# A change to a kernel

A Trainium2 kernel in raw Bass. Each change is traced through the code before it is run; then its result is given, and at the end why.

## The inputs

From the reference program:

~~~python
kernel_name = 'mk_seq_postln_d1_jaxref_r4_360aa1'
_drawn_inputs = setup_inputs
def setup_inputs(seed: int=0):
    np.random.seed(seed)
    _w = jnp.asarray
    def _L0_attn_setup():
        import math
        import jax, jax.numpy as jnp
        import numpy as np
        EPS_SUM = 1e-07
        EPS_NORM = 1e-12
        def _l2norm(x, axis):
            n = jnp.sqrt(jnp.sum(x * x, axis=axis, keepdims=True))
            return x / jnp.maximum(n, EPS_NORM)
        key = jax.random.key(seed)
        ks = jax.random.split(key, 5)
        b, N, C = (4, 1024, 256)
        x = jax.random.normal(ks[0], (b, N, C), dtype=jnp.float32)
        Wqkv = jax.random.normal(ks[1], (C, 3 * C), dtype=jnp.float32) / math.sqrt(C)
        bqkv = jax.random.normal(ks[2], (3 * C,), dtype=jnp.float32) * 0.01
        Wln = jax.random.normal(ks[3], (C, C), dtype=jnp.float32) / math.sqrt(C)
        bln = jax.random.normal(ks[4], (C,), dtype=jnp.float32) * 0.01
        return {'x': x, 'Wqkv': Wqkv, 'bqkv': bqkv, 'Wln': Wln, 'bln': bln}
    _L0_attn_in = _L0_attn_setup()
    def _L0_ffn_setup():
        import jax, jax.numpy as jnp
        import numpy as np
        B, S, D = (4, 1024, 256)
        E, H = (16, 128)
        key = jax.random.key(seed)
        k0, k1, k2, k3 = jax.random.split(key, 4)
        std = 1.0 / np.sqrt(D)
        input_tensor = jax.random.normal(k0, (B, S, D), dtype=jnp.float32)
        expert_sel = jax.random.normal(k1, (E, D), dtype=jnp.float32) * std
        keys = jax.random.normal(k2, (E, D, H), dtype=jnp.float32) * std
        values = jax.random.normal(k3, (E, H, D), dtype=jnp.float32) * (1.0 / np.sqrt(E * H))
        return {'input_tensor': input_tensor, 'expert_sel': expert_sel, 'keys': keys, 'values': values}
    _L0_ffn_in = _L0_ffn_setup()
    _d = {'L0_attn_x': _L0_attn_in['x'], 'L0_attn_Wqkv': _L0_attn_in['Wqkv'], 'L0_attn_bqkv': _L0_attn_in['bqkv'], 'L0_attn_Wln': _L0_attn_in['Wln'], 'L0_attn_bln': _L0_attn_in['bln'], 'L0_ffn_expert_sel': _L0_ffn_in['expert_sel'], 'L0_ffn_keys': _L0_ffn_in['keys'], 'L0_ffn_values': _L0_ffn_in['values']}
    _x0 = _d['L0_attn_x']
    _d['L0_attn_x'] = jax.random.normal(jax.random.fold_in(jax.random.key(seed), 1), (8, 1024, 256), dtype=_x0.dtype)
    del _x0
    return _d
def setup_inputs(seed=0):
    import zlib
    import numpy as np
    out = dict(_drawn_inputs(seed))
    spreads = {}
    factors = {'L0_attn_bln': 8.0}
    for name, (base, spread) in spreads.items():
        noise = np.random.default_rng([zlib.crc32(name.encode()), seed]).standard_normal(out[name].shape)
        drawn = base * np.exp(spread * noise) if base else spread * noise
        out[name] = jnp.asarray(drawn.astype(out[name].dtype))
    for name, factor in factors.items():
        out[name] = (out[name] * factor).astype(out[name].dtype)
    return out
~~~

## The kernel

This version passes the check below. Parts that the changes do not touch are left out, as marked.

~~~python
from contextlib import ExitStack
import concourse.bass as bass
from concourse import mybir
F32 = mybir.dt.float32
F32R = mybir.dt.float32r
ALU = mybir.AluOpType
ACT = mybir.ActivationFunctionType
AX_X = mybir.AxisListType.X
P = 128
B, N, C = 8, 1024, 256
E, H = 16, 128
M = C // P
T = N // P
GT = 4
GN = GT * P
G = T // GT
STEPS = G * E
LAG = 1
# ... lines 19 to 25 left out
LOOP = dict(
    plan={
# ... lines 28 to 36 left out
    split_xT={4: 0, 8: 1},
    split_x={5: 0, 10: 1, 13: 2, 16: 3},
    bias_x={9: 0, 14: 1, 28: 2, 29: 3},
    scale_q={19: (0,), 20: (1,), 21: (2, 3), 30: (4, 5), 31: (6, 7)},
    gpsimd_xT=(), gpsimd_x=())
FIRST = dict(
    plan={
        7: [("QK", 0)], 8: [("QK", 1)], 9: [("QK", 2), ("GG", 0)], 10: [("QK", 3), ("GG", 1)],
        11: [("QK", 4), ("GG", 2)], 12: [("QK", 5), ("GG", 3)], 13: [("QK", 6), ("GG", 4)],
        14: [("QK", 7), ("GG", 5)], 15: [("GG", 6), ("GG", 7)], 16: [("KS", 0), ("QT", 0)],
        17: [("KV", 0), ("QT", 1)], 18: [("Y", 0)], 19: [("Y", 1), ("XT", 0)], 20: [("Y", 2), ("XT", 1)],
        21: [("Y", 3), ("XT", 2)], 22: [("XT", 3)], 23: [("LG", 0)],
    },
# ... lines 50 to 58 stand in the diff
    if kind in ("Y", "XT"):
        return int(a < GT)
    if kind == "QT":
        return int(a < T // 4)
    if kind == "LG":
# ... lines 64 to 70 stand in the diff
        if kind == "OT":
            g = 0 if s >= E else -1
            if 0 <= G * it + g < G * B:
                out.append((kind, a, g))
        elif 0 <= it + batch_offset(kind, a) < B:
            out.append((kind, a, batch_offset(kind, a)))
    return out
def ring_uses():
    return [(it, s, kind, a, off) for it in range(-1, B + 1) for s in range(STEPS)
            if not (it < 0 and s < FIRST_STEP) for kind, a, off in stages(it, s) if kind in RING_KINDS]
RING = ring_uses()
RING_AT = {u[:4]: n for n, u in enumerate(RING)}
def build_program(nc, x, xT, wqk, wvT, wln, b_qk, b_v, b_ln, esel, keys, values, ident_in, out):
    with ExitStack() as ctx:
# ... lines 85 to 88 left out
        def sem(name):
            return ctx.enter_context(nc.semaphore(name))
# ... lines 91 to 95 left out
        qk_bias = sb("qk_bias", [P, 2 * C])
# ... lines 97 to 103 left out
        xT_h, xT_l = sb("xT_h", [P, G, M, GN], F32R), sb("xT_l", [P, G, M, GN], F32R)
        x_h, x_l = sb("x_h", [P, 2, C], F32R), sb("x_l", [P, 2, C], F32R)
        qk = sb("qk", [P, 2 * C])
        q2 = sb("q2", [P, T, C])
# ... lines 108 to 110 left out
        k2, k4 = sb("k2", [P, 2, C]), sb("k4", [P, C])
        k_sum, k_sum_eps, k_scale = (sb(n, [P, 2]) for n in ("k_sum", "k_sum_eps", "k_scale"))
        k2_h, k2_l = sb("k2_h", [P, 2, C], F32R), sb("k2_l", [P, 2, C], F32R)
        k2_total, k4_total = sb("k2_total", [P, C]), sb("k4_total", [P, C])
# ... lines 115 to 128 left out
        gated = sb("gated", [P, GN])
        gated_h, gated_l = sb("gated_h", [P, 2, GN], F32R), sb("gated_l", [P, 2, GN], F32R)
        oT = sb("oT", [P, M, GN])
        z = sb("z", [P, 2, 2, C])
        z_stats, z_mv = sb("z_stats", [P, 2, 2, 6]), sb("z_mv", [P, 2, 2, 2])
        z_std, z_rstd, z_shift = (sb(n, [P, 2, 2]) for n in ("z_std", "z_rstd", "z_shift"))
        w_stage = [oT[:].rearrange("p a n -> p (a n)"), z[:].rearrange("p a t c -> p (a t c)")]
        wqk_raw = x1[:, 0:4, :].rearrange("p (m a) c -> p m a c", m=M)
# ... lines 137 to 147 left out
        up_bank = [bank("up_bank0"), bank("up_bank1")]
        down_bank = [bank("down_bank0"), bank("down_bank1")]
        qk_bank, g_bank = bank("qk_bank"), bank("g_bank")
        ring_bank = [bank("ring_bank0"), bank("ring_bank1")]
        (w_qk_in, w_v_in, w_ln_in, bias_in, small_in) = map(sem, (
            "w_qk_in", "w_v_in", "w_ln_in", "bias_in", "small_in"))
        piece_in = [sem("piece_in0"), sem("piece_in1")]
        piece_hi, piece_lo = sem("piece_hi"), sem("piece_lo")
        (constants_set, wqk_summed, wqk_mean_set, wqk_hi, wqk_lo, bias_summed, bias_mean_set, qk_bias_set,
         bv_spread, wvl_made, wvl_hi, wvl_lo, esel_hi, esel_lo, bvl_made, bvl_copied, out_bias_set) = map(sem, (
# ... lines 158 to 160 left out
        x_in, xT_in = [sem("x_in0"), sem("x_in1")], sem("xT_in")
        xT_hi, xT_lo = sem("xT_hi"), sem("xT_lo")
        x_hi, x_lo, x_biased = map(sem, ("x_hi", "x_lo", "x_biased"))
        (qk_projected, qk_biased, q_squared, k_squared, q_fourth, k_eps, k_scaled, k_hi, k_fourth, k_lo,
         k_summed, k4_summed, g_added) = map(sem, (
             "qk_projected", "qk_biased", "q_squared", "k_squared", "q_fourth", "k_eps", "k_scaled",
             "k_hi", "k_fourth", "k_lo", "k_summed", "k4_summed", "g_added"))
        (q_lifted, q_rooted, q_floored, q_max, q_scale_set, g_hi, g_lo, cols_summed, cols_copied,
         cols_rooted, cols_inverted, kv_projected, cols_scaled) = map(sem, (
             "q_lifted", "q_rooted", "q_floored", "q_max", "q_scale_set", "g_hi", "g_lo", "cols_summed",
             "cols_copied", "cols_rooted", "cols_inverted", "kv_projected", "cols_scaled"))
        kv_summed, kv_hi, kv_lo = map(sem, ("kv_summed", "kv_hi", "kv_lo"))
        q_scaled = sem("q_scaled")
        q_transposed, qT_hi, qT_lo = map(sem, ("q_transposed", "qT_hi", "qT_lo"))
        (y_projected, y_added, y_stated, y_aggregated, y_rooted, y_inverted, x1_made, x1_transposed,
         x1T_hi, x1T_lo) = map(sem, (
             "y_projected", "y_added", "y_stated", "y_aggregated", "y_rooted", "y_inverted", "x1_made",
             "x1_transposed", "x1T_hi", "x1T_lo"))
        logits_made, logits_low, logits_summed, sel_made = map(sem, (
            "logits_made", "logits_low", "logits_summed", "sel_made"))
# ... lines 181 to 186 stand in the diff
            "z_shift_made", "out_made"))
        stored = [sem("stored0"), sem("stored1")]
        stood = sem("stood")
        def tile(b, t):
            return b * T + (t + 1)
        def pair(b, p):
            return b * (T // 2) + (p + 1)
        def half(b, h):
            return b * G + (h + 1)
        def out_pair(it, goff, p):
            return it * (2 * G) + (goff * 2 + p + 1)
        def at_least(eng, sm, count):
            if not isinstance(count, int) or count > 0:
                eng.wait_ge(sm, count)
# ... lines 201 to 220 left out
        def planned(it, s, kinds):
            return [(k, a, off) for k, a, off in stages(it if isinstance(it, int) else 1, s) if k in kinds]
        def transposed_first(planned_stages):
            return sorted(planned_stages, key=lambda stage: stage[0] != "XT")
        def has(it, off, lo=0):
            return not isinstance(it, int) or lo <= it + off < B
        def run(eng, step):
            for s in range(FIRST_STEP, STEPS):
                step(-1, s)
            for s in range(STEPS):
                step(0, s)
            with eng.Fori(1, B - 1) as it:
                for s in range(STEPS):
                    step(it, s)
            for s in range(STEPS):
                step(B - 1, s)
            for s in range(LAST_STEPS):
# ... lines 238 to 243 stand in the diff
            return it * STEPS + (s - lag)
        x_dram = x.rearrange("b (p t) c -> b p t c", t=T)
        out_dram = out.rearrange("b (p t) c -> b p t c", t=T)
        keys_flat = [keys_h[:].rearrange("p e m h -> p (e m h)"), keys_l[:].rearrange("p e m h -> p (e m h)")]
# ... lines 248 to 251 left out
        def first_group(it, g):
            return isinstance(it, int) and it == 0 and g == 0
        block = ctx.enter_context(nc.Block())
        @block.sync
        def _(sp):
            def load_half(it, h):
                at_least(sp, xT_lo, half(it + 1, h) - 1)
                sp.dma_start(xT_raw[:], xT[it + 1, :, h]).then_inc(xT_in, 16)
                at_least(sp, y_added, tile(it, GT * h + GT - 1))
                sp.dma_start(x_raw[:, GT * h:GT * h + GT],
                             x_dram[it + 1, :, GT * h:GT * h + GT]).then_inc(x_in[h], 16)
            def load_piece(i):
                src = (keys, values)[i % 2]
# ... lines 265 to 271 stand in the diff
                sp.dma_start(out_dram[b, :, t:t + 2], z[:, p]).then_inc(stored[p], 16)
            def move_rows(it, off, g):
                stand_at(sp, sel_made, half(it + off, g))
# ... lines 275 to 282 stand in the diff
            sp.dma_start(wln_raw, wln).then_inc(w_ln_in, 16)
            for dst, src in ((bln_raw, b_ln.partition_broadcast(P)), (bv_col[:], b_v), (esel_raw[:], esel),
                             (ident[:], ident_in)):
                sp.dma_start(dst, src).then_inc(small_in, 16)
# ... lines 287 to 289 left out
            def step(it, s):
                if isinstance(it, int) and (it, s) in PIECE_LOADS:
                    i = 2 + PIECE_LOADS.index((it, s))
                    sp.wait_ge(piece_lo, i - 1)
# ... lines 294 to 304 left out
            for p in range(2):
                sp.wait_ge(stored[p], 16 * G * B)
        @block.gpsimd
        def _(pool):
# ... lines 309 to 312 left out
            def weights_lo(i):
                pool.wait_ge(piece_hi, i + 1)
                nc.gpsimd.tensor_tensor(piece(i, 1), w_stage[i % 2], piece(i, 0).bitcast(F32),
                                        ALU.subtract).then_inc(piece_lo, 1)
            for s in range(FIRST_STEP, STEPS):
                if FIRST["split_x"].get(s - 1) in FIRST["gpsimd_x"]:
                    i = FIRST["split_x"][s - 1]
                    pool.wait_ge(x_hi, i + 1)
                    nc.gpsimd.tensor_tensor(x_l[:], x_raw[:, 2 * i:2 * i + 2], x_h[:].bitcast(F32),
                                            ALU.subtract).then_inc(x_lo, 1)
                if FIRST["split_xT"].get(s - 1) in FIRST["gpsimd_xT"]:
                    h = FIRST["split_xT"][s - 1]
# ... lines 325 to 330 stand in the diff
                for e in range(E):
                    stand_at(pool, gate_applied, grp * E + (e - 1))
                    i, j = divmod(e, 4)
# ... lines 334 to 341 left out
                    if isinstance(grp, int) and grp == 0 and (0, e - 2) in PIECE_STEPS:
# ... lines 343 to 351 left out
        def _(act):
            def copy(dst, src, **kw):
                return nc.scalar.activation(dst, src, ACT.Copy, **kw)
            def wqk_split_hi():
                act.wait_ge(wqk_mean_set, 1)
                for i in range(2 * M):
                    nc.scalar.activation(wqk_hi_flat[:, i], wqk_flat[:, i], ACT.Identity,
                                         bias=minus_mean[:, i:i + 1]).then_inc(wqk_hi, 1)
            def wvl_esel_hi():
                act.wait_ge(wvl_made, 1)
                copy(wvl_h[:].rearrange("p m c -> p (m c)"), down_bank[0][:]).then_inc(wvl_hi, 1)
                act.wait_ge(constants_set, 4)
                act.wait_ge(small_in, 64)
                copy(esel_hl[:, :, 0:E], esel_raw[:])
                copy(esel_h[:, :, 0:E], esel_raw[:]).then_inc(esel_hi, 1)
# ... lines 367 to 369 left out
            def split_hi(it, s):
                sch = schedule(it)
                if s in sch["split_xT"] and has(it, 1):
                    h = sch["split_xT"][s]
                    at_least(act, xT_in, (it + 1) * (16 * G) + 16 * (h + 1))
                    at_least(act, y_projected, tile(it, GT * h + GT - 1))
                    copy(xT_h[:, h], xT_raw[:]).then_inc(xT_hi, 1)
                if s in sch["split_x"] and has(it, 1):
                    i = sch["split_x"][s]
# ... lines 379 to 396 stand in the diff
                act.wait_ge(k_scaled, n)
                at_least(act, g_added, n - 2)
                at_least(act, kv_projected, b)
                copy(k2_h[:, t % 2], k2[:, t % 2], scale=k_scale[:, t % 2:t % 2 + 1]).then_inc(k_hi, 1)
                at_least(act, k4_summed, n - 1)
                nc.scalar.activation(k4[:], k2[:, t % 2], ACT.Square,
                                     scale=k_scale[:, t % 2:t % 2 + 1]).then_inc(k_fourth, 1)
            def early(it, s):
                for kind, t, off in planned(it, s - 1, ("QK", "KS", "LG")):
                    if kind == "LG":
                        act.wait_ge(logits_summed, half(it + off, t))
                        nc.scalar.activation(sel[:], sel[:], ACT.Sigmoid).then_inc(sel_made, 1)
                    elif kind == "QK":
                        k_normalised_hi(it + off, t)
                        if t == T - 1:
                            act.wait_ge(q_lifted, it + off + 1)
                            nc.scalar.activation(q_root[:], q4_lifted[:], ACT.Sqrt).then_inc(q_rooted, 1)
                    else:
                        act.wait_ge(cols_copied, it + off + 1)
                        nc.scalar.activation(col_norm[:], col_sums[:, 0:M], ACT.Sqrt).then_inc(cols_rooted, 1)
            def late(it, s):
# ... lines 418 to 431 stand in the diff
                    elif kind == "KV":
                        for m in range(M):
                            act.wait_ge(kv_summed, b * M + m + 1)
                            act.wait_ge(cols_scaled, b + 1)
                            at_least(act, y_projected, b * T)
                            copy(kvw_h[:, m], kvw[:, m], scale=col_scale[:, m, 0:1]).then_inc(kv_hi, 1)
                    elif kind == "QT":
                        act.wait_ge(q_transposed, pair(b, a))
                        at_least(act, y_projected, tile(b, 2 * a - 3))
                        copy(qT_h[:, a % 2].rearrange("p t m n -> p (t m n)"),
                             ring_of(it, s, kind, a)[:]).then_inc(qT_hi, 1)
                    elif kind == "Y":
# ... lines 444 to 453 left out
                    elif kind == "LG":
                        act.wait_ge(logits_made, half(b, a))
                        for j in range(4):
                            at_least(act, rows_in[j], b * (16 * G) + 16 * a)
                        at_least(act, sel_spread, b * STEPS + a * E - (E - 1))
                        copy(sel[:], ring_of(it, s, kind, a)[LOW:LOW + E, :]).then_inc(logits_low, 1)
                    elif kind == "OT":
                        n = out_pair(it, off, a)
                        act.wait_ge(z_aggregated, 2 * n)
                        nc.scalar.activation(z_std[:, a], z_mv[:, a, :, 1], ACT.Sqrt,
                                             bias=eps_ln[:]).then_inc(z_rooted, 1)
            def step(it, s):
                early(it, s)
                if step_exists(it, s):
                    f = step_no(it, s)
                    act.wait_ge(gate_applied, f + 1)
# ... lines 470 to 493 stand in the diff
        def _(dve):
            V = nc.vector
            def wqk_split_lo():
                dve.wait_ge(w_qk_in, 16)
                V.tensor_reduce(minus_mean[:], wqk_flat, AX_X, ALU.add).then_inc(wqk_summed, 1)
                dve.wait_ge(wqk_summed, 1)
                V.tensor_scalar(minus_mean[:], minus_mean[:], -1.0 / C, None, ALU.mult).then_inc(wqk_mean_set, 1)
                dve.wait_ge(wqk_mean_set, 1)
                for i in range(2 * M):
                    dve.wait_ge(wqk_hi, i + 1)
# ... lines 504 to 509 stand in the diff
                V.tensor_scalar(bias_mean[:], bias_mean[:], 1.0 / C, None, ALU.mult).then_inc(bias_mean_set, 1)
                dve.wait_ge(bias_mean_set, 1)
                for a in range(2):
                    V.tensor_scalar(qk_bias[:, a * C:(a + 1) * C], bqk_raw[:, a], bias_mean[:, a:a + 1],
                                    None, ALU.subtract).then_inc(qk_bias_set, 1)
            def spread_bv():
# ... lines 516 to 518 left out
                for m in range(M):
                    V.tensor_scalar(bv_wide[:, m], ones[:], bv_col[:, m:m + 1], None,
                                    ALU.mult).then_inc(bv_spread, 1)
            def wvl_esel_lo():
                dve.wait_ge(wvl_hi, 1)
                V.tensor_tensor(wvl_l[:].rearrange("p m c -> p (m c)"), down_bank[0][:],
                                wvl_h[:].bitcast(F32).rearrange("p m c -> p (m c)"),
                                ALU.subtract).then_inc(wvl_lo, 1)
                dve.wait_ge(bvl_made, 1)
                V.tensor_copy(bvl[:], down_bank[1][:, 0:C]).then_inc(bvl_copied, 1)
                dve.wait_ge(bvl_copied, 1)
                V.tensor_tensor(out_bias[:], bvl[:], bln_raw, ALU.add).then_inc(out_bias_set, 1)
                dve.wait_ge(esel_hi, 1)
                V.tensor_tensor(esel_hl[:, :, LOW:LOW + E], esel_raw[:], esel_h[:, :, 0:E].bitcast(F32),
                                ALU.subtract).then_inc(esel_lo, 1)
                dve.wait_ge(out_bias_set, 1)
            def split_lo(it, s):
                sch = schedule(it)
                if s - 1 in sch["split_xT"] and has(it, 1) and sch["split_xT"][s - 1] not in sch["gpsimd_xT"]:
                    h = sch["split_xT"][s - 1]
                    dve.wait_ge(xT_hi, half(it + 1, h))
                    V.tensor_tensor(xT_l[:, h], xT_raw[:], xT_h[:, h].bitcast(F32),
                                    ALU.subtract).then_inc(xT_lo, 1)
                if s - 1 in sch["split_x"] and has(it, 1) and sch["split_x"][s - 1] not in sch["gpsimd_x"]:
                    i = sch["split_x"][s - 1]
                    pair_x = x_raw[:, 2 * i:2 * i + 2]
                    dve.wait_ge(x_hi, pair(it + 1, i))
                    V.tensor_tensor(x_l[:], pair_x, x_h[:].bitcast(F32), ALU.subtract).then_inc(x_lo, 1)
                if s in sch["bias_x"] and has(it, 1):
                    i = sch["bias_x"][s]
                    pair_x = x_raw[:, 2 * i:2 * i + 2]
# ... lines 550 to 555 stand in the diff
                for kind, a, off in transposed_first(
                        planned(it, s - 1, ("QK", "GG", "KS", "KV", "QT", "Y", "XT", "OT"))):
                    b = it + off
                    if kind == "QK":
                        dve.wait_ge(k_squared, tile(b, a))
                        V.tensor_scalar(k_sum_eps[:, a % 2:a % 2 + 1], k_sum[:, a % 2:a % 2 + 1], EPS_SUM,
                                        None, ALU.add).then_inc(k_eps, 1)
                        dve.wait_ge(k_eps, tile(b, a))
                        V.reciprocal(k_scale[:, a % 2:a % 2 + 1],
                                     k_sum_eps[:, a % 2:a % 2 + 1]).then_inc(k_scaled, 1)
                        if a == T - 1:
                            dve.wait_ge(q_fourth, tile(b, a))
                            V.tensor_scalar(q4_lifted[:], q4_sum[:], LIFT * LIFT, 1e-30, ALU.mult,
                                            ALU.max).then_inc(q_lifted, 1)
                            V.tensor_scalar(q_floor[:], q_sum[:], EPS_SUM, EPS_NORM * LIFT, ALU.add,
                                            ALU.mult).then_inc(q_floored, 1)
                    elif kind == "GG" and a == T - 1:
                        dve.wait_ge(g_hi, b + 1)
                        V.tensor_tensor(gT_l[:].rearrange("p m c -> p (m c)"), g_bank[:],
                                        gT_h[:].bitcast(F32).rearrange("p m c -> p (m c)"),
                                        ALU.subtract).then_inc(g_lo, 1)
                    elif kind == "KS":
# ... lines 578 to 580 left out
                        V.tensor_scalar(col_scale[:], col_scale[:], float(N) ** -0.5, None,
                                        ALU.mult).then_inc(cols_scaled, 1)
                    elif kind == "KV":
                        for m in range(M):
                            dve.wait_ge(kv_hi, b * M + m + 1)
                            V.scalar_tensor_tensor(out=kvw_l[:, m], in0=kvw[:, m], scalar=col_scale[:, m, 0:1],
                                                   in1=kvw_h[:, m].bitcast(F32), op0=ALU.mult,
                                                   op1=ALU.subtract).then_inc(kv_lo, 1)
                    elif kind == "QT":
                        dve.wait_ge(qT_hi, pair(b, a))
                        V.tensor_tensor(qT_l[:, a % 2].rearrange("p t m n -> p (t m n)"),
                                        ring_of(it, s - 1, kind, a)[:],
                                        qT_h[:, a % 2].bitcast(F32).rearrange("p t m n -> p (t m n)"),
                                        ALU.subtract).then_inc(qT_lo, 1)
                    elif kind == "Y":
# ... lines 596 to 599 left out
                        layer_norm(x1[:, a], y[:, a % 2], y_mv[:, a % 2],
                                   y_rstd[:, a % 2:a % 2 + 1]).then_inc(x1_made, 1)
                    elif kind == "XT":
                        g, i = divmod(a, GT)
                        dve.wait_ge(x1T_hi, tile(b, a))
                        V.tensor_tensor(x1T_l[:, g, :, i * P:(i + 1) * P],
                                        ring_of(it, s - 1, kind, a)[:, 0:C].rearrange("p (m n) -> p m n", m=M),
                                        x1T_h[:, g, :, i * P:(i + 1) * P].bitcast(F32),
                                        ALU.subtract).then_inc(x1T_lo, 1)
                    elif kind == "OT":
                        n = out_pair(it, off, a)
                        dve.wait_ge(z_rooted, n)
                        V.reciprocal(z_rstd[:, a], z_std[:, a]).then_inc(z_inverted, 1)
                        dve.wait_ge(z_inverted, n)
# ... lines 614 to 631 stand in the diff
                                        ALU.mult).then_inc(k_summed, 1)
                    else:
# ... lines 634 to 643 stand in the diff
                        b = it + off
                        dve.wait_ge(q_rooted, b + 1)
                        dve.wait_ge(q_floored, b + 1)
                        V.tensor_tensor(q_root[:], q_root[:], q_floor[:], ALU.max).then_inc(q_max, 1)
                        dve.wait_ge(q_max, b + 1)
                        V.reciprocal(q_scale[:], q_root[:]).then_inc(q_scale_set, 1)
                for kind, a, off in planned(it, s, ("KS", "KV", "Y", "LG", "OT")):
                    b = it + off
# ... lines 652 to 658 left out
                    elif kind == "KV":
                        dve.wait_ge(kv_projected, b + 1)
                        dve.wait_ge(cols_copied, b + 1)
                        for m in range(M):
                            V.scalar_tensor_tensor(out=kvw[:, m], in0=bvl[:], scalar=col_sums[:, M + m, 0:1],
                                                   in1=ring_of(it, s, kind, a)[:, m * C:(m + 1) * C],
                                                   op0=ALU.mult, op1=ALU.add).then_inc(kv_summed, 1)
                    elif kind == "LG":
                        dve.wait_ge(logits_low, half(b, a))
                        V.tensor_tensor(sel[:], ring_of(it, s, kind, a)[0:E, :], sel[:],
                                        ALU.add).then_inc(logits_summed, 1)
                    elif kind == "Y":
# ... lines 671 to 673 left out
                        V.tensor_tensor(y[:, a % 2], ring_of(it, s, kind, a)[:, 0:C], x_raw[:, a],
                                        ALU.add).then_inc(y_added, 1)
# ... lines 676 to 679 left out
                    elif kind == "OT":
                        n = out_pair(it, off, a)
                        t = GT * (off % G) + 2 * a
                        dve.wait_ge(o_transposed, n)
                        at_least(dve, stored[a], it * (16 * G) + off * 16)
                        if isinstance(it, int) and it == 0:
                            dve.wait_ge(piece_lo, WPIECES)
                        V.tensor_tensor(z[:, a].rearrange("p t c -> p (t c)"), ring_of(it, s, kind, a)[:],
                                        x1[:, t:t + 2].rearrange("p t c -> p (t c)"),
                                        ALU.add).then_inc(z_added, 1)
# ... lines 690 to 692 left out
                        for i in range(2):
                            stand_at(dve, z_stated, 2 * n - 1 + i)
                            V.bn_aggr(z_mv[:, a, i], z_stats[:, a, i]).then_inc(z_aggregated, 1)
                if s in schedule(it)["scale_q"] and has(it, 1):
                    for t in schedule(it)["scale_q"][s]:
                        dve.wait_ge(q_scale_set, it + 2)
# ... lines 699 to 711 stand in the diff
                    dve.wait_ge(up_made, f + 1)
                    dve.wait_ge(sel_spread, f + 1)
                    at_least(dve, gated_lo, f)
# ... lines 715 to 720 stand in the diff
                    V.tensor_tensor(gated_l[:, s % 2], gated[:],
                                    gated_h[:, s % 2].bitcast(F32), ALU.subtract).then_inc(gated_lo, 1)
            run(dve, step)
        @block.tensor
        def _(pe):
            mm = nc.tensor.matmul
            def product(dst, pairs, start, stop=True, **kw):
                n = 3 * len(pairs)
                i = 0
                for (lh, ll), (rh, rl) in pairs:
                    for lhs, rhs in ((lh, rh), (lh, rl), (ll, rh)):
                        last = mm(dst, lhs, rhs, start=start and i == 0, stop=stop and i == n - 1, **kw)
                        i += 1
                return last
            def both(hi, lo, *index):
                return hi[index], lo[index]
            def make_wvl():
                pe.wait_ge(w_v_in, 16)
                pe.wait_ge(w_ln_in, 16)
                for c in range(M):
                    for m in range(M):
                        last = mm(down_bank[0][:, c * C:(c + 1) * C], wvT_raw[:, m, c * P:(c + 1) * P],
                                  wln_raw[:, m], start=(m == 0), stop=(m == M - 1))
                last.then_inc(wvl_made, 1)
                pe.wait_ge(bv_spread, M)
                for m in range(M):
                    last = mm(down_bank[1][:, 0:C], bv_wide[:, m], wln_raw[:, m], start=(m == 0),
                              stop=(m == M - 1))
                last.then_inc(bvl_made, 1)
            pe.wait_ge(wqk_lo, 2 * M)
            ALL = slice(None)
            def layer1(it, s):
                for kind, a, off in planned(it, s, ("QK", "GG", "KS", "KV", "QT", "Y", "XT", "LG", "OT")):
                    b = it + off
                    if kind in RING_KINDS:
                        bk, read, count = ring_place(it, s, kind, a)
                        if read is not None:
                            at_least(pe, read, count)
# ... lines 759 to 766 stand in the diff
                        pe.wait_ge(k_lo, tile(b, a))
                        pe.wait_ge(x_lo, pair(b, a // 2))
                        if a == 0:
                            at_least(pe, g_lo, b)
                        for m in range(M):
                            last = product(g_bank[:, m * C:(m + 1) * C],
                                           [(both(x_h, x_l, ALL, a % 2, slice(m * P, (m + 1) * P)),
                                             both(k2_h, k2_l, ALL, a % 2, ALL))],
                                           start=(a == 0 and m == 0), stop=(a == T - 1),
                                           skip_group_check=True)
                        last.then_inc(g_added, 1)
                    elif kind == "KS":
                        pe.wait_ge(k_summed, tile(b, T - 1))
                        pe.wait_ge(k4_summed, tile(b, T - 1))
                        for i, total in enumerate((k4_total, k2_total)):
                            for m in range(M):
                                j = 2 * (i * M + m)
                                last = mm(bk[:, j:j + 2], total[:, m * P:(m + 1) * P], ones[:, 0:2],
                                          start=True, stop=True)
# ... lines 786 to 791 stand in the diff
                                             both(wvl_h, wvl_l, ALL, m, ALL)) for m in range(M)], start=True)
                        last.then_inc(kv_projected, 1)
                    elif kind == "QT":
                        pe.wait_ge(q_scaled, tile(b, 2 * a + 1))
                        for i in range(2):
                            for m in range(M):
                                j = (i * M + m) * P
                                last = nc.tensor.transpose(bk[:, j:j + P], q2[:, 2 * a + i, m * P:(m + 1) * P],
                                                           ident[:])
                        last.then_inc(q_transposed, 1)
                    elif kind == "Y":
# ... lines 803 to 805 left out
                        product(bk[:, 0:C],
                                [(both(xT_h, xT_l, ALL, h, m, slice(i * P, (i + 1) * P)),
                                  both(wvl_h, wvl_l, ALL, m, ALL)) for m in range(M)] +
                                [(both(qT_h, qT_l, ALL, (a // 2) % 2, a % 2, m, ALL),
                                  both(kvw_h, kvw_l, ALL, m, ALL)) for m in range(M)],
                                start=True).then_inc(y_projected, 1)
                    elif kind == "XT":
                        pe.wait_ge(x1_made, tile(b, a))
                        for m in range(M):
                            last = nc.tensor.transpose(bk[:, m * P:(m + 1) * P], x1[:, a, m * P:(m + 1) * P],
                                                       ident[:])
# ... lines 817 to 822 stand in the diff
                        last.then_inc(logits_made, 1)
                    elif kind == "OT":
                        n = out_pair(it, off, a)
                        pe.wait_ge(o_copied, n - a - 1 + M)
                        for i in range(2):
                            for m in range(M):
                                j = (i * M + m) * P
                                t = 2 * a + i
                                last = nc.tensor.transpose(bk[:, j:j + P], oT[:, m, t * P:(t + 1) * P], ident[:])
                        last.then_inc(o_transposed, 1)
            def step(it, s):
                if step_exists(it, s):
                    g, e = divmod(s, E)
# ... lines 836 to 838 left out
                    if first_group(it, g) and e % (E // 4) == 0:
                        pe.wait_ge(piece_lo, 2 * (e // 4) + 1)
                    at_least(pe, gate_applied, f - 1)
                    product(up_bank[s % 2][:], [(both(keys_h, keys_l, ALL, e, m, ALL),
# ... lines 843 to 854 stand in the diff
                    grp = 2 * it + (s - LAG) // E
                    pe.wait_ge(gated_lo, f + 1)
                    if first_group(it, (s - LAG) // E) and e % (E // 4) == 0:
                        pe.wait_ge(piece_lo, 2 * (e // 4) + 2)
                    if e == 0:
# ... lines 860 to 865 stand in the diff
                    last.then_inc(down_made, 1)
            run(pe, step)
def kernel(**inputs):
# ... lines 869 to 900 left out
~~~

## The check

Each version is built for the chip and then run in the instruction-level simulator with its race detector on. The run must end, and the outputs must be finite and agree with the reference within bounds. A version can fail by a data race, a semaphore race, a deadlock, NaN or inf, wrong values, a read of memory that it has not written, or a refusal by the build. The simulator fills memory that was never written with NaN and refuses most reads of bytes that still belong to an earlier tile.

## Change 1, to the kernel above

~~~diff
--- before.py
+++ after.py
@@ -50,9 +50,12 @@
     split_xT={4: 0, 9: 1}, split_x={5: 0, 9: 1, 11: 2, 13: 3}, bias_x={17: 0, 18: 1, 25: 2, 26: 3},
     scale_q={15: (0, 1), 16: (2, 3), 24: (4, 5, 6, 7)},
     gpsimd_xT=(), gpsimd_x=())
+LAST = dict(plan={1: [("OT", 0), ("OT", 1)]}, split_xT={}, split_x={}, bias_x={}, scale_q={},
+            gpsimd_xT=(), gpsimd_x=())
+LAST_STEPS = 3
 RING_KINDS = ("QT", "Y", "XT", "LG", "OT", "KS", "KV")
 FIRST_STEP = min(FIRST["split_xT"])
-LAST_STEPS = max(s for s, todo in LOOP["plan"].items() if s < E and any(k == "OT" for k, _ in todo)) + 2
+SETUP_STEPS = (6, 8, 9, 10)
 PIECE_STEPS = ((-1, 9), (-1, 12), (-1, 15), (-1, 17), (0, 1), (0, 3), (0, 5), (0, 7))
 PIECE_LOADS = ((-1, 14), (-1, 15), (-1, 17), (-1, 18), (0, 2), (0, 3))
 def batch_offset(kind, a):
@@ -64,7 +67,9 @@
         return 1 - a
     return 1
 def schedule(it):
-    return FIRST if isinstance(it, int) and it < 0 else LOOP
+    if isinstance(it, int) and (it < 0 or it == B):
+        return FIRST if it < 0 else LAST
+    return LOOP
 def stages(it, s):
     out = []
     for kind, a in schedule(it)["plan"].get(s, ()):
@@ -181,6 +186,8 @@
         rows_in = [sem("rows_in%d" % j) for j in range(4)]
         sel_spread, up_made, gate_applied, gated_hi, gated_lo, down_made = map(sem, (
             "sel_spread", "up_made", "gate_applied", "gated_hi", "gated_lo", "down_made"))
+        last_out_made = sem("last_out_made")
+        last_half_made = sem("last_half_made")
         o_copied = sem("o_copied")
         (o_transposed, z_added, z_stated, z_aggregated, z_rooted, z_inverted, z_shift_made, out_made) = map(sem, (
             "o_transposed", "z_added", "z_stated", "z_aggregated", "z_rooted", "z_inverted",
@@ -238,6 +245,14 @@
                 step(B, s)
         def it_is(it, s, first):
             return isinstance(it, int) and it < 0 and s == first
+        def first_iteration(it):
+            return isinstance(it, int) and it < 0
+        def qk_bank_of(it, t):
+            return up_bank[1] if first_iteration(it) and t % 2 else qk_bank
+        def qk_of(it, t):
+            return gated if first_iteration(it) and t % 2 else qk
+        def last_iteration(it):
+            return isinstance(it, int) and it == B
         def step_exists(it, s, lag=0):
             return not isinstance(it, int) or 0 <= it * STEPS + s - lag < B * STEPS
         def step_no(it, s, lag=0):
@@ -265,7 +280,11 @@
                 sp.dma_start(w_stage[i % 2], src[:, (i // 2) * WPIECE:(i // 2 + 1) * WPIECE]
                              ).then_inc(piece_in[i % 2], 16)
             def store_pair(it, goff, p):
-                at_least(sp, out_made, 2 * out_pair(it, goff, p))
+                if last_iteration(it):
+                    sp.wait_ge(out_made, 2 * out_pair(it, goff, -1) + p + 1)
+                    sp.wait_ge(last_out_made, p + 1)
+                else:
+                    at_least(sp, out_made, 2 * out_pair(it, goff, p))
                 g = goff % G
                 b = it + (goff - g) // G
                 t = GT * g + 2 * p
@@ -275,8 +294,8 @@
                 at_least(sp, sel_spread, (it + off) * STEPS + g * E)
                 for j in (1, 2, 3, 0):
                     sp.dma_start(sel_rows[0:P:32, j], sel[j:E:4, :]).then_inc(rows_in[j], 16)
+            sp.dma_start(wqk_raw, wqk).then_inc(w_qk_in, 16)
             sp.dma_start(xT_raw[:], xT[0, :, 0]).then_inc(xT_in, 16)
-            sp.dma_start(wqk_raw, wqk).then_inc(w_qk_in, 16)
             sp.dma_start(bqk_raw, b_qk.partition_broadcast(P)).then_inc(bias_in, 16)
             sp.dma_start(x_raw[:, 0:GT], x_dram[0, :, 0:GT]).then_inc(x_in[0], 16)
             sp.dma_start(wvT_raw, wvT).then_inc(w_v_in, 16)
@@ -325,6 +344,11 @@
                     pool.wait_ge(xT_hi, h + 1)
                     nc.gpsimd.tensor_tensor(xT_l[:, h], xT_raw[:], xT_h[:, h].bitcast(F32),
                                             ALU.subtract).then_inc(xT_lo, 1)
+                for kind, t, off in planned(-1, s - 1, ("QK",)):
+                    if t > 0:
+                        pool.wait_ge(k_fourth, tile(0, t))
+                        pool.wait_ge(k4_summed, tile(0, t - 1))
+                        nc.gpsimd.tensor_tensor(k4_total[:], k4_total[:], k4[:], ALU.add).then_inc(k4_summed, 1)
                 if (-1, s) in PIECE_STEPS:
                     weights_lo(PIECE_STEPS.index((-1, s)))
             def spread_group(grp):
@@ -379,18 +403,19 @@
                     at_least(act, x_in[i // 2], (it + 1) * 16 + 16)
                     at_least(act, g_added, tile(it + 1, 2 * i - 1))
                     copy(x_h[:], x_raw[:, 2 * i:2 * i + 2]).then_inc(x_hi, 1)
-            def squares(b, t):
+            def squares(it, b, t):
                 n = tile(b, t)
+                room = qk_of(it, t)
                 act.wait_ge(qk_biased, n)
                 at_least(act, q_transposed, pair(b - 1, t // 2))
                 at_least(act, q_scale_set, b)
-                nc.scalar.activation(q2[:, t], qk[:, 0:C], ACT.Square,
+                nc.scalar.activation(q2[:, t], room[:, 0:C], ACT.Square,
                                      accum_out=q_sum[:, t:t + 1]).then_inc(q_squared, 1)
                 at_least(act, k_summed, n - 2)
-                nc.scalar.activation(k2[:, t % 2], qk[:, C:2 * C], ACT.Square,
+                nc.scalar.activation(k2[:, t % 2], room[:, C:2 * C], ACT.Square,
                                      accum_out=k_sum[:, t % 2:t % 2 + 1]).then_inc(k_squared, 1)
                 act.wait_ge(q_squared, n)
-                nc.scalar.activation(qk[:, 0:C], q2[:, t], ACT.Square,
+                nc.scalar.activation(room[:, 0:C], q2[:, t], ACT.Square,
                                      accum_out=q4_sum[:, t:t + 1]).then_inc(q_fourth, 1)
             def k_normalised_hi(b, t):
                 n = tile(b, t)
@@ -418,14 +443,14 @@
                 for kind, a, off in planned(it, s - 1, ("OT",)):
                     n = out_pair(it, off, a)
                     act.wait_ge(z_shift_made, n)
-                    for i in range(2):
+                    for i in range(2 if not last_iteration(it) else 1):
                         nc.scalar.activation(z[:, a, i], z[:, a, i], ACT.Identity, bias=z_shift[:, a, i:i + 1],
                                              scale=z_rstd[:, a, i:i + 1]).then_inc(out_made, 1)
                 for kind, a, off in transposed_first(
                         planned(it, s, ("QK", "GG", "KV", "QT", "Y", "XT", "LG", "OT"))):
                     b = it + off
                     if kind == "QK":
-                        squares(b, a)
+                        squares(it, b, a)
                     elif kind == "GG" and a == T - 1:
                         act.wait_ge(g_added, tile(b, a))
                         copy(gT_h[:].rearrange("p m c -> p (m c)"), g_bank[:]).then_inc(g_hi, 1)
@@ -470,24 +495,27 @@
                     at_least(act, down_made, f - 1)
                     copy(gated_h[:, s % 2], gated[:]).then_inc(gated_hi, 1)
                 late(it, s)
+                if it_is(it, s, 4):
+                    wqk_split_hi()
                 split_hi(it, s)
                 if it_is(it, s, 22):
                     act.wait_ge(constants_set, 4)
                     nc.scalar.activation(table_ahead[:], eps_ln[:], ACT.Sigmoid)
-                if it_is(it, s, 4):
-                    wqk_split_hi()
-                if it_is(it, s, 9):
+                if it_is(it, s, SETUP_STEPS[2]):
                     wvl_esel_hi()
                 if isinstance(it, int) and (it, s) in PIECE_STEPS:
                     weights_hi(PIECE_STEPS.index((it, s)))
                 if (s - LAG) % E == E - 1 and step_exists(it, s, LAG):
                     f = step_no(it, s, LAG)
                     grp = 2 * it + ((s - LAG) // E)
-                    act.wait_ge(down_made, f + 1)
+                    if last_iteration(it):
+                        act.wait_ge(last_half_made, 1)
+                    else:
+                        act.wait_ge(down_made, f + 1)
                     at_least(act, o_transposed, 2 * grp)
                     if first_group(it, (s - LAG) // E):
                         act.wait_ge(piece_lo, WPIECES)
-                    for m in range(M):
+                    for m in range(M if not last_iteration(it) else 1):
                         copy(oT[:, m], down_bank[m][:]).then_inc(o_copied, 1)
             run(act, step)
         @block.vector
@@ -504,6 +532,7 @@
                     V.scalar_tensor_tensor(out=wqk_lo_flat[:, i], in0=wqk_flat[:, i], scalar=minus_mean[:, i:i + 1],
                                            in1=wqk_hi_flat[:, i].bitcast(F32), op0=ALU.add,
                                            op1=ALU.subtract).then_inc(wqk_lo, 1)
+            def centre_qk_bias():
                 dve.wait_ge(bias_in, 16)
                 V.tensor_reduce(bias_mean[:], bqk_raw, AX_X, ALU.add).then_inc(bias_summed, 1)
                 dve.wait_ge(bias_summed, 1)
@@ -550,6 +579,11 @@
                     dve.wait_ge(x_lo, pair(it + 1, i))
                     V.tensor_tensor(pair_x, pair_x, out_bias[:].unsqueeze(1).broadcast_to((P, 2, C)),
                                     ALU.add).then_inc(x_biased, 1)
+            def add_qk_bias(it, s):
+                for kind, t, off in planned(it, s, ("QK",)):
+                    dve.wait_ge(qk_projected, tile(it + off, t))
+                    at_least(dve, q_fourth, tile(it + off, t) - (2 if first_iteration(it) else 1))
+                    V.tensor_tensor(qk_of(it, t)[:], qk_bank_of(it, t)[:], qk_bias[:], ALU.add).then_inc(qk_biased, 1)
             def layer_norm(dst, src, mv, rstd):
                 return V.tensor_scalar(dst, src, mv[:, 0:1], rstd, ALU.subtract, ALU.mult)
             def early(it, s):
@@ -614,18 +648,16 @@
                         V.scalar_tensor_tensor(out=z_shift[:, a], in0=z_mv[:, a, :, 0], scalar=-1.0,
                                                in1=z_rstd[:, a], op0=ALU.mult, op1=ALU.mult
                                                ).then_inc(z_shift_made, 1)
+                        if last_iteration(it):
+                            layer_norm(z[:, a, 1], z[:, a, 1], z_mv[:, a, 1],
+                                       z_rstd[:, a, 1:2]).then_inc(last_out_made, 1)
             def late(it, s):
-                for kind, a, off in planned(it, s, ("QK",)):
-                    dve.wait_ge(qk_projected, tile(it + off, a))
-                    at_least(dve, q_fourth, tile(it + off, a) - 1)
-                    V.tensor_tensor(qk[:], qk_bank[:], qk_bias[:], ALU.add).then_inc(qk_biased, 1)
+                if not first_iteration(it):
+                    add_qk_bias(it, s)
                 for kind, a, off in planned(it, s - 1, ("QK",)):
                     n = tile(it + off, a)
                     p = a % 2
-                    dve.wait_ge(k_hi, n)
-                    V.scalar_tensor_tensor(out=k2_l[:, p], in0=k2[:, p], scalar=k_scale[:, p:p + 1],
-                                           in1=k2_h[:, p].bitcast(F32), op0=ALU.mult,
-                                           op1=ALU.subtract).then_inc(k_lo, 1)
+                    dve.wait_ge(k_scaled, n)
                     if a == 0:
                         at_least(dve, cols_summed, it + off)
                         V.tensor_scalar(k2_total[:], k2[:, p], k_scale[:, p:p + 1], None,
@@ -634,10 +666,17 @@
                         dve.wait_ge(k_summed, n - 1)
                         V.scalar_tensor_tensor(out=k2_total[:], in0=k2[:, p], scalar=k_scale[:, p:p + 1],
                                                in1=k2_total[:], op0=ALU.mult, op1=ALU.add).then_inc(k_summed, 1)
-                    dve.wait_ge(k_fourth, n)
-                    if a == 0:
+                    dve.wait_ge(k_hi, n)
+                    V.scalar_tensor_tensor(out=k2_l[:, p], in0=k2[:, p], scalar=k_scale[:, p:p + 1],
+                                           in1=k2_h[:, p].bitcast(F32), op0=ALU.mult,
+                                           op1=ALU.subtract).then_inc(k_lo, 1)
+                    if first_iteration(it) and a > 0:
+                        pass
+                    elif a == 0:
+                        dve.wait_ge(k_fourth, n)
                         V.tensor_copy(k4_total[:], k4[:]).then_inc(k4_summed, 1)
                     else:
+                        dve.wait_ge(k_fourth, n)
                         dve.wait_ge(k4_summed, n - 1)
                         V.tensor_tensor(k4_total[:], k4_total[:], k4[:], ALU.add).then_inc(k4_summed, 1)
                     if a == T - 1:
@@ -699,13 +738,17 @@
                         V.tensor_scalar(q2[:, t], q2[:, t], q_scale[:, t:t + 1], LIFT, ALU.mult,
                                         ALU.mult).then_inc(q_scaled, 1)
             def step(it, s):
+                if first_iteration(it):
+                    add_qk_bias(it, s)
                 early(it, s)
+                if it_is(it, s, 5):
+                    wqk_split_lo()
                 split_lo(it, s)
                 if it_is(it, s, 5):
-                    wqk_split_lo()
-                if it_is(it, s, 6):
+                    centre_qk_bias()
+                if it_is(it, s, SETUP_STEPS[0]):
                     spread_bv()
-                if it_is(it, s, 10):
+                if it_is(it, s, SETUP_STEPS[3]):
                     wvl_esel_lo()
                 if step_exists(it, s):
                     f = step_no(it, s)
@@ -715,6 +758,10 @@
                     V.scalar_tensor_tensor(out=gated[:], in0=up_bank[s % 2][:], scalar=0.0,
                                            in1=sel_all[:, s % 2], op0=ALU.max,
                                            op1=ALU.mult).then_inc(gate_applied, 1)
+                if last_iteration(it) and s == LAG - 1:
+                    dve.wait_ge(down_made, B * STEPS)
+                    at_least(dve, o_transposed, 2 * (G * B - 1))
+                    V.tensor_copy(oT[:, 1], down_bank[1][:]).then_inc(o_copied, 1)
                 late(it, s)
                 if step_exists(it, s):
                     dve.wait_ge(gated_hi, f + 1)
@@ -759,8 +806,8 @@
                     if kind == "QK":
                         h, i = divmod(a, GT)
                         pe.wait_ge(xT_lo, half(b, h))
-                        at_least(pe, qk_biased, tile(b, a) - 1)
-                        product(qk_bank[:], [(both(xT_h, xT_l, ALL, h, m, slice(i * P, (i + 1) * P)),
+                        at_least(pe, qk_biased, tile(b, a) - (2 if first_iteration(it) else 1))
+                        product(qk_bank_of(it, a)[:], [(both(xT_h, xT_l, ALL, h, m, slice(i * P, (i + 1) * P)),
                                               both(wqk_h, wqk_l, ALL, m, ALL)) for m in range(M)],
                                 start=True).then_inc(qk_projected, 1)
                     elif kind == "GG":
@@ -786,6 +833,9 @@
                         last.then_inc(cols_summed, 1)
                     elif kind == "KV":
                         pe.wait_ge(g_lo, b + 1)
+                        if first_iteration(it):
+                            pe.wait_ge(wvl_lo, 1)
+                            pe.wait_ge(out_bias_set, 1)
                         for c in range(M):
                             last = product(bk[:, c * C:(c + 1) * C],
                                            [(both(gT_h, gT_l, ALL, m, slice(c * P, (c + 1) * P)),
@@ -817,6 +867,8 @@
                         last.then_inc(x1_transposed, 1)
                     elif kind == "LG":
                         pe.wait_ge(x1T_lo, tile(b, GT * a + GT - 1))
+                        if first_iteration(it):
+                            pe.wait_ge(esel_lo, 1)
                         for m in range(M):
                             mm(bk[:], esel_hl[:, m], x1T_h[:, a, m], start=(m == 0), stop=False)
                             last = mm(bk[:], esel_h[:, m], x1T_l[:, a, m], start=False, stop=(m == M - 1))
@@ -843,12 +895,8 @@
                                                  both(x1T_h, x1T_l, ALL, g, m, ALL)) for m in range(M)],
                             start=True).then_inc(up_made, 1)
                 layer1(it, s)
-                if it_is(it, s, 8):
+                if it_is(it, s, SETUP_STEPS[1]):
                     make_wvl()
-                if it_is(it, s, 15):
-                    pe.wait_ge(wvl_lo, 1)
-                    pe.wait_ge(esel_lo, 1)
-                    pe.wait_ge(out_bias_set, 1)
                 if step_exists(it, s, LAG):
                     e = (s - LAG) % E
                     f = step_no(it, s, LAG)
@@ -860,6 +908,8 @@
                         at_least(pe, o_copied, M * grp)
                     for c in range(M):
                         r = (s - LAG) % 2
+                        if c == 1 and last_iteration(it):
+                            last.then_inc(last_half_made, 1)
                         last = product(down_bank[c][:], [(both(vals_h, vals_l, ALL, e, slice(c * P, (c + 1) * P)),
                                                           both(gated_h, gated_l, ALL, r, ALL))],
                                        start=(e == 0), stop=(e == E - 1))
~~~

### Trace

1. Hunks in diff order.
- A `LAST` plan puts both `OT` pairs at step 1, `LAST_STEPS = 3`, and `SETUP_STEPS` holds 6, 8, 9, 10. `schedule` returns `LAST` at `it == B`.
- Semaphores `last_out_made` and `last_half_made` are new. Helpers choose `up_bank[1]` and `gated` for odd tiles of iteration -1.
- `store_pair` waits differ at the end; the wqk DMA goes first.
- Pool adds k4 into `k4_total` for t > 0 of iteration -1.
- ACT: `squares` uses `room`, and the last OT writes only z row 0. `wqk_split_hi` moves up, and the last oT copy is m = 0 only.
- DVE: `centre_qk_bias` is split off, and `add_qk_bias` runs first in iteration -1. `k_summed` moves before `k_lo`, k4 work is skipped, and DVE takes the last z row 1 and oT[:, 1].
- PE: QK banks and counts change. The waits on `wvl_lo`, `out_bias_set` and `esel_lo` move to KV and LG, and `last_half_made` is raised.

2. Last plan numbers. At it=8, s=1, `stages` gives g=-1 and 16-1 < 16, so both pairs exist. `out_pair` gives n=31 and n=32. PE, DVE late and ACT late act at s=1; DVE early and ACT late at s=2, which three steps include. The old formula was also the last OT step plus 2. Other kinds have offset 0 or 1 and would be filtered out at it=8 anyway. The ring table is rebuilt from `stages`. The body of `ring_place` is left out; the two OT entries are consecutive in RING.

3. Stores. `store_pair(8, -1, p)` waits `out_made` >= 2*30+p+1, so 61 or 62. ACT raised 60 before, then one per pair. `last_out_made` >= p+1 is raised by DVE once per pair, in order. Each store therefore has both rows. `stored[a]` before the z write is 256-16 = 240, meaning 15 stores per slot. The ending wait of 256 is met by the sixteenth.

4. Is `layer_norm` on z[:, a, 1] ordered? `z_inverted` >= n is waited before it, and `z_rooted` n implies `z_aggregated` 2n. ACT touches only z[:, a, 0] after `z_shift_made`. The expression (z-mean)*rstd equals the scale and shift form. Disjoint rows, same value.

5. Last down products. They run at (8,0): f=255, e=15. With c == 1, `last` is the c=0 matmul, which takes `last_half_made`; the c=1 matmul takes `down_made` 256. ACT reads `down_bank[0]` while PE writes `down_bank[1]`. The Trainium skill's PSUM page says different banks run clean, and that matmuls complete in program order, so the early signal is a real completion.

6. Could the two engines raising `o_copied` confuse a wait? ACT gives 30 before. PE's last `M * grp` wait is 30, and it precedes `down_made` 256, on which DVE waits before its copy. Increments 31 and 32 may arrive either way round; OT waits n-a-1+M = 31-0-1+2 = 32 and 32-1-1+2 = 32. Both are needed. Both writers also wait `o_transposed` >= 30 for the older oT readers. No ambiguous count.

7. Odd tiles in iteration -1. PE QK a waits `qk_biased` >= a-1, so tile a-2 has left its bank. DVE waits `q_fourth` >= a-1 before rewriting the same room. The k square of tile a-2 also read that room; DVE early in the previous step waited `k_squared` a-1. Covered.

8. Who protects `up_bank[1]` and `gated` afterwards? At (0,1), f=1 and `gate_applied` >= 0 waits for nothing. PE has already waited `k_lo` 8 in GG 7, and DVE raised that after its bias read of tile 7. The gate's write of `gated` at (0,0) follows DVE's own `q_fourth` >= 8 at a == T-1, and `k_squared` 8. Iteration 0 tile 0 uses `qk` behind `q_fourth` >= 8. Both handovers hold. Whether a setup buffer shares bytes with `gated` lies in left-out lines.

9. `k_summed` now precedes `k_lo`. ACT writes k2[:, t%2] after `k_summed` >= n-2, which no longer implies the `k_lo` read of tile t-2. Does anything else? `squares` first waits `qk_biased` n. In iteration -1 that add starts step s, after the late part of step s-1, which did `k_lo` of tile t-2. In other iterations late at s-1 likewise comes before late at s. DVE is a strict FIFO in the Trainium skill's tensor-engine page. Example: tile 4 at step 11 starts after step 10's `k_lo` of tile 2. The lost order is supplied by `qk_biased`. The k2_h and k2_l reuse still runs through `k_hi` with `g_added` n-2.

10. k4 on Pool. DVE copies at t=0 and raises 1; Pool waits `k_fourth` t+1 and `k4_summed` t, giving 2 to 8. ACT waits `k4_summed` n-1 before rewriting k4. KS waits 8. For n=9 DVE first waited `cols_summed` 1, so the KS read is done. The increments form a chain. DVE no longer waits `k_fourth` for t>0, which also guarded `k_scale`. The rewrite for tile t+2 follows `k_squared` n+2, raised on ACT after `k_fourth` n.

11. Cycles from the earlier `add_qk_bias`? Step 12 needs QK5, which follows PE's GG2. GG2 needs `k_lo` 3 (DVE late, step 10) and `x_lo` 2 (split at step 10). Step 14 needs QK7 after GG4: `k_lo` 5 from step 12, `x_lo` 3 from step 12. QK4 at 11 needs `xT_lo` 2 from step 10. ACT's split at 11 waits `g_added` 4, GG3, needing `k_lo` 4 from DVE step 11 and `k_hi` 4 from ACT's early part, already issued. Its split at 13 waits `g_added` 6, needing `k_lo` 6 from DVE step 13, and QK7 needs only `qk_biased` 6.

12. Pool cycles. At step 9 Pool adds t=1 and then waits `piece_hi` 1, raised at ACT's step 9. ACT early at 10 needs `k4_summed` 2, already placed before that wait. Step 12 adds t=4 before piece 1; ACT early 13 needs 5. Step 14 gives 7 for ACT early 15. No ring of waits.

13. Setup motion. At step 4 ACT splits wqk first; DVE reaches the mean at step 5 with no dependency on xT. The bias centring precedes QK 0 at step 7. KV at 17 waits `wvl_lo` and `out_bias_set` before the first use of wvl; Y follows it. LG at 23 waits `esel_lo`. `down_bank` reuse at (0,1) follows `out_bias_set`.

14. Weighing. The riskiest new access is ACT's rewrite of k2 against the later `k_lo` read; `act.wait_ge(qk_biased, n)` closes it. The early reuse of `gated` is next, with aliases unseen. New operands are SBUF for Pool and one PSUM input for DVE. No printed line yields a fault, so the forecast is a pass.

Verdict before the run: it passes the check (chance of passing: 85 in 100).

### Result

The version passed the check.

## Why change 1 passed

A near version failed with a semaphore race:

~~~text
SemaphoreRace: SP (I-226) waits for semaphore $200 out_made >= 62, which can be met by DVE (I-3434) (incremented it to 61), Activation (I-1582) (incremented it to 62) and also by DVE (I-3434) (incremented it to 61), Activation (I-1582) (incremented it to 62), Activation (I-1584) (incremented it to 64): on hardware the wait may pass after either.
~~~

From that version to this one:

~~~diff
--- before.py
+++ after.py
@@ -187,4 +187,5 @@
         sel_spread, up_made, gate_applied, gated_hi, gated_lo, down_made = map(sem, (
             "sel_spread", "up_made", "gate_applied", "gated_hi", "gated_lo", "down_made"))
+        last_out_made = sem("last_out_made")
         last_half_made = sem("last_half_made")
         o_copied = sem("o_copied")
@@ -280,5 +281,9 @@
                              ).then_inc(piece_in[i % 2], 16)
             def store_pair(it, goff, p):
-                at_least(sp, out_made, 2 * out_pair(it, goff, p))
+                if last_iteration(it):
+                    sp.wait_ge(out_made, 2 * out_pair(it, goff, -1) + p + 1)
+                    sp.wait_ge(last_out_made, p + 1)
+                else:
+                    at_least(sp, out_made, 2 * out_pair(it, goff, p))
                 g = goff % G
                 b = it + (goff - g) // G
@@ -646,5 +651,5 @@
                         if last_iteration(it):
                             layer_norm(z[:, a, 1], z[:, a, 1], z_mv[:, a, 1],
-                                       z_rstd[:, a, 1:2]).then_inc(out_made, 1)
+                                       z_rstd[:, a, 1:2]).then_inc(last_out_made, 1)
             def late(it, s):
                 if not first_iteration(it):
~~~

The easiest place to break is the last store pair, where rows of one z slot now come from two engines. In iteration 8, ACT writes `z[:, a, 0]` and raises `out_made`; DVE writes `z[:, a, 1]`.

The near version let DVE raise `out_made` too, and SP waited for `2 * out_pair(8, -1, 0)` = 62. From a base of 60, the message gives DVE (I-3434) 61 and ACT (I-1582) 62, but also a path with ACT (I-1584) in it. The pairing is likely: I-3434 is pair 31's row 1, and I-1582 and I-1584 are ACT's rows of pairs 31 and 32. A shared count of 62, short of the final total, does not say which rows are finished. The rule is that, where each increment adds 1 as on `out_made`, an increment which a wait does not count must be ordered after the wait, or after the increments that the wait counts; it races when it is ordered after neither.

The passing version has one raiser per counter here. ACT alone takes `out_made` to 61 and 62, which `2 * out_pair(it, goff, -1) + p + 1` names, and DVE alone takes `last_out_made` to 1 and 2. SP waits for both before each store.

`o_copied` is also shared by ACT and DVE, but both OT waits ask for 32, the total of both final increments, so their order is immaterial. Whether the near version's store would go wrong on a chip is not run; DVE's code places pair 31's `layer_norm` before pair 32's `z_shift_made`.

The trace in hindsight. Step 3 decided it: it counted 60 as ACT's base, waits of 61 or 62, and one `last_out_made` increment per pair. It did not say that sharing the counter would be a semaphore race, though step 6 asked that very question of `o_copied` and correctly found 32 for both waits. The pass supports the closings in steps 9 to 12 on k2, k4 and the ring of waits. Steps 2 (`ring_place`), 8 (aliases of `gated`) and 9 (iterations that use the LOOP plan) rested partly on left-out lines; the simulator reported nothing there, which does not settle the chip.

To carry over. When a change splits the writes behind one semaphore between two engines, check each wait below the final total: if an increment that it does not count is ordered neither after the wait nor after the increments that it counts, count each engine's writes on its own semaphore, or wait for the total of all of them.
